# A change to a kernel

A Trainium2 kernel in raw Bass. Each change is traced through the code before it is run; then its result is given, and at the end why.

## The inputs

From the reference program:

~~~python
kernel_name = 'mk_seq_preln_d1_jaxref_r8_4cb5c0'
_drawn_inputs = setup_inputs
def setup_inputs(seed: int=0):
    np.random.seed(seed)
    _w = jnp.asarray
    def _L0_attn_setup():
        import jax, jax.numpy as jnp
        import numpy as np
        HEADS = 16
        DIM_HEAD = 64
        EPS = 1e-08
        key = jax.random.key(seed)
        ks = jax.random.split(key, 5)
        B, N, D = (2, 256, 128)
        inner = HEADS * DIM_HEAD
        return {'x': jax.random.normal(ks[0], (B, N, D), jnp.float32), 'Wq': jax.random.normal(ks[1], (D, inner), jnp.float32) * D ** (-0.5), 'Wkv': jax.random.normal(ks[2], (D, 2 * inner), jnp.float32) * D ** (-0.5), 'Wo': jax.random.normal(ks[3], (inner, D), jnp.float32) * inner ** (-0.5), 'bo': jax.random.normal(ks[4], (D,), jnp.float32) * 0.02}
    _L0_attn_in = _L0_attn_setup()
    def _L0_ffn_setup():
        import jax, jax.numpy as jnp
        import numpy as np
        E, H, I = (8, 128, 64)
        NG, TKG, TOPK = (4, 2, 4)
        SCALE = 2.5
        def _mlp(x, wg, wu, wd):
            return jax.nn.silu(x @ wg) * (x @ wu) @ wd
        key = jax.random.key(seed)
        ks = jax.random.split(key, 8)
        s = 0.02
        return {'hidden_states': jax.random.normal(ks[0], (32, 32, H), jnp.float32), 'gate_w': jax.random.normal(ks[1], (E, H), jnp.float32) * np.float32(np.sqrt(2.0 / H)), 'correction_bias': jnp.zeros((E,), jnp.float32), 'Wg': jax.random.normal(ks[2], (E, H, I), jnp.float32) * s, 'Wu': jax.random.normal(ks[3], (E, H, I), jnp.float32) * s, 'Wd': jax.random.normal(ks[4], (E, I, H), jnp.float32) * s, 'Wg_s': jax.random.normal(ks[5], (H, I), jnp.float32) * s, 'Wu_s': jax.random.normal(ks[6], (H, I), jnp.float32) * s, 'Wd_s': jax.random.normal(ks[7], (I, H), jnp.float32) * s}
    _L0_ffn_in = _L0_ffn_setup()
    _d = {'L0_attn_x': _L0_attn_in['x'], 'L0_attn_Wq': _L0_attn_in['Wq'], 'L0_attn_Wkv': _L0_attn_in['Wkv'], 'L0_attn_Wo': _L0_attn_in['Wo'], 'L0_attn_bo': _L0_attn_in['bo'], 'L0_ffn_gate_w': _L0_ffn_in['gate_w'], 'L0_ffn_correction_bias': _L0_ffn_in['correction_bias'], 'L0_ffn_Wg': _L0_ffn_in['Wg'], 'L0_ffn_Wu': _L0_ffn_in['Wu'], 'L0_ffn_Wd': _L0_ffn_in['Wd'], 'L0_ffn_Wg_s': _L0_ffn_in['Wg_s'], 'L0_ffn_Wu_s': _L0_ffn_in['Wu_s'], 'L0_ffn_Wd_s': _L0_ffn_in['Wd_s']}
    _x0 = _d['L0_attn_x']
    _d['L0_attn_x'] = jax.random.normal(jax.random.fold_in(jax.random.key(seed), 1), (4, 1024, 128), dtype=_x0.dtype)
    del _x0
    return _d
def setup_inputs(seed=0):
    import zlib
    import numpy as np
    out = dict(_drawn_inputs(seed))
    spreads = {'L0_ffn_correction_bias': (0.0, 0.8)}
    factors = {'L0_attn_bo': 2.799,
     'L0_ffn_gate_w': 8.0,
     'L0_ffn_Wg': 8.0,
     'L0_ffn_Wu': 8.0,
     'L0_ffn_Wd': 8.0,
     'L0_ffn_Wg_s': 8.0,
     'L0_ffn_Wu_s': 8.0,
     'L0_ffn_Wd_s': 8.0}
    for name, (base, spread) in spreads.items():
        noise = np.random.default_rng([zlib.crc32(name.encode()), seed]).standard_normal(out[name].shape)
        drawn = base * np.exp(spread * noise) if base else spread * noise
        out[name] = jnp.asarray(drawn.astype(out[name].dtype))
    for name, factor in factors.items():
        out[name] = (out[name] * factor).astype(out[name].dtype)
    return out
~~~

## The kernel

This version passes the check below. Parts that the changes do not touch are left out, as marked.

~~~python
from contextlib import ExitStack
import concourse.bass as bass
from concourse import mybir
from concourse.alu_op_type import AluOpType as ALU
F32 = mybir.dt.float32
F32R = mybir.dt.float32r
ACT = mybir.ActivationFunctionType
AX = mybir.AxisListType
P = 128
BANK = 512
LN_EPS = 1e-5
DEN_EPS = 1e-8
TOPK_EPS = 1e-20
ROUTED_SCALE = 2.5
TOPK, TOP_GROUPS = 4, 2
STEPS = 16
P_SLOTS = 8
PT_SLOTS = 4
LAG_T = 5
LAG_PV = 7
SHARED = {1: ("project", 0), 2: ("q", 0), 4: ("q", 1), 6: ("k", 0), 8: ("k", 1),
          10: ("project", 1), 12: ("v", 0), 14: ("v", 1)}
FILL = {("q", 0): 0, ("q", 1): 1, ("k", 0): 2, ("k", 1): 3, ("v", 0): 4, ("v", 1): 5}
FILLS = len(FILL)
SPLITS = 4
def groups_before(step):
    return sum(1 if s // 2 < 4 else 2 for s in range(step))
GROUPS = groups_before(STEPS)
def at_least(eng, sem, value):
    if isinstance(value, int) and value <= 0:
        return
    eng.wait_ge(sem, value)
def build(nc, x, Wq, Wkv, Wo, bo, gate_wT, bias, Wg, Wu, Wd, Wg_s, Wu_s, Wd_s, out):
    B, N, D = x.shape
    INNER = Wq.shape[1]
    DH = 64
    HP = INNER // P
    PAIRS = B * HP
    TB = N // P
    TILES = B * TB
    E, _, I = Wg.shape
    EI = E * I
    KD = EI // P
    NG = 4
    GS = E // NG
    QSCALE = float(DH) ** -0.5
    HALF = N // 2
    GT = HALF // P
# ... lines 49 to 51 left out
    STACK_DMAS = 12
# ... lines 53 to 55 left out
    with ctx:
        def sb(name, shape, dt=F32):
            return ctx.enter_context(nc.sbuf_tensor(name, shape, dt))
        def pb(name, shape):
            return ctx.enter_context(nc.psum_tensor(name, shape, F32))
        def sem(name):
            return ctx.enter_context(nc.semaphore(name))
        ident = sb("ident", [P, P])
        causal = sb("causal", [P, P])
        earlier = sb("earlier", [P, E, E])
# ... lines 66 to 73 left out
        stream = sb("stream", [P, TILES, D])
        xT = sb("xT", [P, B * N])
        stats = sb("stats", [P, TILES, 6])
# ... lines 77 to 104 left out
        actT = [probs[4 + i][:, 0:(KD + 1) * P] for i in range(2)]
        result = [xcur[i][:, 0:GT * D] for i in range(2)]
# ... lines 107 to 119 left out
        t_ps = [pb(f"t_ps{i}", [P, BANK]) for i in range(2)]
        o_ps = pb("o_ps", [P, BANK])
        m_ps = pb("m_ps", [P, BANK])
        sh_ps = [o_ps, m_ps]
# ... lines 124 to 153 left out
        f_T = sem("f_T")
        f_T_taken = sem("f_T_taken")
        f_logits = sem("f_logits")
        f_scores = sem("f_scores")
# ... lines 158 to 160 left out
        f_up = sem("f_up")
        f_sig = sem("f_sig")
        f_sigw = sem("f_sigw")
        f_silu = sem("f_silu")
        f_act = sem("f_act")
        f_actT = sem("f_actT")
        f_actT_taken = sem("f_actT_taken")
        f_down = sem("f_down")
        f_result = sem("f_result")
        stored = sem("stored")
        block = ctx.enter_context(nc.Block())
        CONST_LOADS = 10
        LOADS = 4
        def half(c):
            return slice(c * HALF, (c + 1) * HALF)
        def tile_cols(t):
            return slice(t * P, (t + 1) * P)
        def all_pairs(eng, pair):
            pair(0, 0, True, False, True)
            with eng.Fori(0, (PAIRS - 2) // 2) as i:
                pair(i * 2 + 1, 1, True, True, True)
                pair(i * 2 + 2, 0, True, True, True)
            pair(PAIRS - 1, 1, True, True, False)
            pair(PAIRS, 0, False, True, False)
        def all_groups(eng, group):
            groups = TILES // GT
            group(-1, 1, False, False, True)
            group(0, 0, True, False, True)
            group(1, 1, True, True, True)
            with eng.Fori(0, (groups - 4) // 2) as i:
                group(i * 2 + 2, 0, True, True, True)
                group(i * 2 + 3, 1, True, True, True)
            group(groups - 2, 0, True, True, True)
            group(groups - 1, 1, True, True, False)
            group(groups, 0, False, True, False)
        def lagging(n, s, lag, cur, prev):
            u = s - lag
            if u >= 0:
                return (n, u, 0) if cur else None
            return (n - 1, u + STEPS, 1) if prev else None
        @block.sync
        def _(sp):
            for b in range(B):
                sp.dma_start(stream[:, b * TB:(b + 1) * TB, :],
                             x_t[:, b * TB:(b + 1) * TB, :]).then_inc(x_loaded[b], 16)
            sp.dma_start(bo_all[:], bo.partition_broadcast(P)).then_inc(w_loaded, 16)
            sp.dma_start(bias_all[:], bias.partition_broadcast(P)).then_inc(w_loaded, 16)
            sp.dma_start(wo[:], Wo_t).then_inc(w_loaded, 16)
            sp.dma_start(wgate[:], gate_wT).then_inc(w_loaded, 16)
            sp.dma_start(wg[:].rearrange("h (e i) -> h e i", e=E),
                         Wg.rearrange("e h i -> h e i")).then_inc(w_loaded, 16)
            sp.dma_start(wu[:].rearrange("h (e i) -> h e i", e=E),
                         Wu.rearrange("e h i -> h e i")).then_inc(w_loaded, 16)
            sp.dma_start(wshared[:, 0:I], Wg_s).then_inc(w_loaded, 16)
            sp.dma_start(wshared[:, I:2 * I], Wu_s).then_inc(w_loaded, 16)
            sp.dma_start(wd[:, 0:KD, :], Wd_t).then_inc(w_loaded, 16)
            sp.dma_start(wd[0:I, KD, :], Wd_s).then_inc(w_loaded, 16)
            def load(parity, c, token):
                sp.dma_start(wcur[parity][:, 0, :], Wq[:, bass.ds(c, P)]).then_inc(pair_loaded[parity], 16)
                sp.dma_start(wcur[parity][:, 1, :], Wkv[:, bass.ds(c, P)]).then_inc(pair_loaded[parity], 16)
                sp.dma_start(wcur[parity][:, 2, :],
                             Wkv[:, INNER:2 * INNER][:, bass.ds(c, P)]).then_inc(pair_loaded[parity], 16)
                sp.dma_start(xcur[parity][:], xT[:, bass.ds(token, N)]).then_inc(pair_loaded[parity], 16)
            def place(m):
                if isinstance(m, int):
                    return m % HP * P, m // HP * N
                return (m & (HP - 1)) * P, ((m >> 3) & (B - 1)) * N
            def stack_q(m, parity):
                for rows, part in ((0, q_high), (DH, q_low)):
                    for h in range(2):
                        sp.dma_start(q_stack[parity][rows:rows + DH, h, :].bitcast(F32),
                                     part[h * DH:(h + 1) * DH, :].bitcast(F32)).then_inc(stacked, 16)
            def stack_k(m, parity):
                for stack, part in ((kh_stack, k_high), (kl_stack, k_low)):
                    for rows in (0, DH):
                        for h in range(2):
                            sp.dma_start(stack[parity][rows:rows + DH, h, :].bitcast(F32),
                                         part[h * DH:(h + 1) * DH, :].bitcast(F32)).then_inc(stacked, 16)
            def prepare(m, parity):
                at_least(sp, low_ready, m * SPLITS + 2)
                stack_q(m, parity)
                at_least(sp, low_ready, m * SPLITS + SPLITS)
                stack_k(m, parity)
            sp.wait_ge(xT_ready, 2 * B)
            for m in range(2):
                load(m, *place(m))
            prepare(0, 0)
            def pair(n, parity, cur, prev, nxt):
                prepare(n + 1, 1 - parity)
                if not isinstance(n, int) or n + 2 < PAIRS:
                    load(parity, *place(n + 2))
            pair(0, 0, True, False, True)
            with sp.Fori(0, (PAIRS - 4) // 2) as i:
                pair(i * 2 + 1, 1, True, True, True)
                pair(i * 2 + 2, 0, True, True, True)
            pair(PAIRS - 3, 1, True, True, True)
            pair(PAIRS - 2, 0, True, True, True)
        @block.gpsimd
        def _(pool):
            nc.gpsimd.memset(ident[:], 0.0)
            nc.gpsimd.memset(causal[:], 1.0)
            nc.gpsimd.memset(earlier[:], 1.0).then_inc(consts_set, 1)
            pool.wait_ge(consts_set, 1)
            nc.gpsimd.affine_select(out=ident[:], in_=ident[:], compare_op=ALU.not_equal, fill=1.0,
                                    base=0, pattern=[[-1, P]], channel_multiplier=1)
            nc.gpsimd.affine_select(out=causal[:], in_=causal[:], compare_op=ALU.is_ge, fill=0.0,
                                    base=0, pattern=[[-1, P]], channel_multiplier=1)
            nc.gpsimd.affine_select(out=earlier[:], in_=earlier[:], compare_op=ALU.is_gt, fill=0.0,
                                    base=0, pattern=[[1, E], [-1, E]],
                                    channel_multiplier=0).then_inc(consts_done, 1)
            pool.wait_ge(w_loaded, CONST_LOADS * 16)
            for b in range(B):
                pool.wait_ge(normed_ready, 2 * b + 2)
                nc.gpsimd.tensor_tensor(
                    stream[:, b * TB:(b + 1) * TB, :], stream[:, b * TB:(b + 1) * TB, :],
                    bo_all[:].unsqueeze(1).to_broadcast([P, TB, D]), ALU.add).then_inc(bo_added, 1)
            def pair(n, parity, cur, prev, nxt):
                if not cur:
                    return
                for s in range(STEPS):
                    t, pr = s // 2, probs[s % P_SLOTS]
                    pool.wait_ge(rden_ready, n * STEPS + s + 1)
                    ins = nc.gpsimd.tensor_tensor(pr[:, 0:P], pr[:, 0:P],
                                                  rden[:, s:s + 1].to_broadcast([P, P]), ALU.mult)
                    if t > 0:
                        ins = nc.gpsimd.tensor_scalar(pr[:, P:(t + 1) * P], pr[:, P:(t + 1) * P],
                                                      rden[:, s:s + 1], 1.0, ALU.mult, ALU.mult)
                    ins.then_inc(scaled, 1)
            all_pairs(pool, pair)
            def weigh(g, par, j):
                n = g * GT + j
                pool.wait_ge(f_sig, n + 1)
                if j == 0:
                    pool.wait_ge(f_weight, g + 1)
                sg = sig[j % 2][:, 0:EI].rearrange("p (e i) -> p e i", e=E)
                nc.gpsimd.tensor_tensor(sg, sg, weight[par][:, j, :].unsqueeze(2).to_broadcast([P, E, I]),
                                        ALU.mult).then_inc(f_sigw, 1)
            with pool.Fori(0, B) as i:
                for par in range(2):
                    for j in range(GT):
                        weigh(i * 2 + par, par, j)
        @block.scalar
        def _(sc):
            sc.wait_ge(var_ready, 1)
            nc.scalar.activation(std[:], var[:], ACT.Sqrt).then_inc(std_ready, 1)
            with sc.Fori(0, B) as b:
                for c in range(2):
                    sc.wait_ge(normed_T, b * 2 + c + 1)
                    nc.scalar.copy(xT[:, bass.ds(b * N + c * HALF, HALF)], t_ps[c][:]).then_inc(xT_ready, 1)
            def take(m, parity, what, c):
                i = FILL[what, c]
                sc.wait_ge(filled, m * FILLS + i + 1)
                if what == "v":
                    if c == 0:
# ... lines 315 to 321 left out
                nc.scalar.activation(high[:, half(c)], m_ps[:], ACT.Copy,
                                     scale=QSCALE if what == "q" else 1.0).then_inc(act_took, 1)
            for what, c in FILL:
                take(0, 0, what, c)
            def exps(n, s):
                t, slot = s // 2, s % P_SLOTS
                if s >= P_SLOTS:
                    at_least(sc, t_ready, n * GROUPS + groups_before(s - P_SLOTS + 1))
                else:
                    at_least(sc, t_ready, (n - 1) * GROUPS + groups_before(s - P_SLOTS + 1 + STEPS))
                sc.wait_ge(max_ready, n * STEPS + s + 1)
                src, dst = s_ps[s % 2], probs[slot]
                if t > 0:
                    nc.scalar.activation(dst[:, 0:t * P], src[:, 0:t * P], ACT.Exp,
                                         bias=neg_max[:, s:s + 1], accum_out=den_left[:, s:s + 1])
                nc.scalar.activation(dst[:, tile_cols(t)], src[:, tile_cols(t)], ACT.Exp,
                                     bias=neg_max[:, s:s + 1]).then_inc(exp_done, 1)
            def take_T(n, u):
                t = u // 2
                at_least(sc, pv_done, n * TB + t - 1)
                for j0 in range(0, t + 1, 4):
                    k = min(4, t + 1 - j0)
                    g = groups_before(u) + j0 // 4
                    sc.wait_ge(t_ready, n * GROUPS + g + 1)
                    nc.scalar.copy(probsT[u % PT_SLOTS][:, j0 * P:(j0 + k) * P],
                                   t_ps[g % 2][:, 0:k * P]).then_inc(t_taken, 1)
            def pair(n, parity, cur, prev, nxt):
                for s in range(STEPS):
                    if cur:
                        exps(n, s)
                    late = lagging(n, s, LAG_T, cur, prev)
                    if late:
                        take_T(late[0], late[1])
                    if s in SHARED and nxt and SHARED[s][0] != "project":
                        take(n + 1, 1 - parity, *SHARED[s])
            all_pairs(sc, pair)
            sc.wait_ge(var_ready, 2)
            nc.scalar.activation(std[:], var[:], ACT.Sqrt).then_inc(std_ready, 1)
            def route_in(g, par):
                sc.wait_ge(f_T, g + 1)
                at_least(sc, f_up, (g - 1) * GT)
                nc.scalar.copy(ffn_T[par], t_ps[0][:]).then_inc(f_T_taken, 1)
                sc.wait_ge(f_logits, g + 1)
                at_least(sc, f_weight, g - 1)
                nc.scalar.activation(scores[par][:].rearrange("p t e -> p (t e)"),
                                     t_ps[1][:, 0:GT * E], ACT.Sigmoid).then_inc(f_scores, 1)
            def expert(g, par, j):
                n, k = g * GT + j, j % 2
                sc.wait_ge(f_up, n + 1)
                at_least(sc, f_silu, n - 1)
                nc.scalar.activation(sig[k][:, 0:EI], s_ps[k][:, 0:EI], ACT.Sigmoid)
                nc.scalar.activation(sig[k][:, EI:EI + I], sh_ps[k][:, 0:I],
                                     ACT.Sigmoid).then_inc(f_sig, 1)
            def expert_T(g, par, j):
                n, k = g * GT + j, j % 2
                at_least(sc, f_down, n - 1)
                sc.wait_ge(f_actT, n + 1)
                nc.scalar.copy(actT[k][:, 0:EI], t_ps[0][:])
                nc.scalar.copy(actT[k][0:I, EI:EI + P], t_ps[1][0:I, 0:P]).then_inc(f_actT_taken, 1)
            def group(g, par, cur, prev, nxt):
                if cur:
                    expert(g, par, 0)
                if prev:
                    expert_T(g - 1, 1 - par, GT - 1)
                if nxt:
                    route_in(g + 1, 1 - par)
                if cur:
                    for j in range(1, GT):
                        expert(g, par, j)
                        expert_T(g, par, j - 1)
                if prev:
                    store(g - 1, 1 - par)
            def store(g, par):
                sc.wait_ge(f_result, g * GT + GT)
                sc.dma_start(out_t[:, bass.ds(g * GT, GT), :],
                             result[par].rearrange("p (t d) -> p t d", d=D)).then_inc(stored, 16)
            all_groups(sc, group)
            sc.wait_ge(stored, TILES // GT * 16)
        @block.vector
        def _(dve):
            links = [0]
            def link(ins):
                links[0] += 1
                ins.then_inc(stat_link, 1)
                dve.wait_ge(stat_link, links[0])
            def spread():
                me, mo = stats[:, :, 1], stats[:, :, 4]
                nc.vector.tensor_tensor(mean2[:], me, mo, ALU.add)
                nc.vector.tensor_tensor(diff[:], me, mo, ALU.subtract)
                link(nc.vector.tensor_tensor(m2[:], stats[:, :, 2], stats[:, :, 5], ALU.add))
                nc.vector.tensor_scalar(mean[:], mean2[:], 0.5, None, ALU.mult)
                link(nc.vector.scalar_tensor_tensor(var[:], diff[:], 0.25, diff[:], ALU.mult, ALU.mult))
                link(nc.vector.scalar_tensor_tensor(var[:], m2[:], 1.0 / D, var[:], ALU.mult, ALU.add))
                nc.vector.tensor_scalar(var[:], var[:], LN_EPS, None, ALU.add).then_inc(var_ready, 1)
            def norm(dst, tile):
                return nc.vector.tensor_scalar(dst, stream[:, bass.ds(tile, 1), :],
                                               mean[:, bass.ds(tile, 1)], rstd[:, bass.ds(tile, 1)],
                                               ALU.subtract, ALU.mult)
            for b in range(B):
                dve.wait_ge(x_loaded[b], 16)
                for t in range(b * TB, (b + 1) * TB):
                    last = nc.vector.bn_stats(stats[:, t, :], stream[:, t, :])
            link(last)
            spread()
            dve.wait_ge(std_ready, 1)
            link(nc.vector.reciprocal(rstd[:], std[:]))
            for b in range(B):
                for c in range(2):
                    if b > 0:
                        dve.wait_ge(normed_T, 2 * b - 1 + c)
                    for t in range(4 * c, 4 * c + 4):
                        tile = b * TB + t
                        last = nc.vector.tensor_scalar(normed[:, t, :], stream[:, tile, :],
                                                       mean[:, tile:tile + 1], rstd[:, tile:tile + 1],
                                                       ALU.subtract, ALU.mult)
                    last.then_inc(normed_ready, 1)
            def low(m, what, c):
                dve.wait_ge(act_took, m * FILLS + FILL[what, c] + 1)
                high, rest = (q_high, q_low) if what == "q" else (k_high, k_low)
                nc.vector.scalar_tensor_tensor(
                    rest[:, half(c)], m_ps[:], QSCALE if what == "q" else 1.0,
                    high[:, half(c)].bitcast(F32), ALU.mult, ALU.subtract).then_inc(low_ready, 1)
            for what, c in FILL:
                if what != "v":
                    low(0, what, c)
            dve.wait_ge(consts_done, 1)
            dve.wait_ge(bo_added, B)
            def row_max(n, s):
                dve.wait_ge(s_ready, n * STEPS + s + 1)
                nc.vector.tensor_reduce(neg_max[:, s:s + 1], s_ps[s % 2][:], AX.X, ALU.max,
                                        negate=True).then_inc(max_ready, 1)
            def diagonal(n, s):
                dve.wait_ge(exp_done, n * STEPS + s + 1)
                blk = probs[s % P_SLOTS][:, tile_cols(s // 2)]
                nc.vector.scalar_tensor_tensor(blk, blk, 1.0, causal[:], ALU.mult, ALU.mult,
                                               accum_out=den_diag[:, s:s + 1]).then_inc(diag_done, 1)
            def denominator(n, s):
                dve.wait_ge(diag_done, n * STEPS + s + 1)
                if s // 2 > 0:
                    ins = nc.vector.tensor_scalar(den[:, s:s + 1], den_left[:, s:s + 1],
# ... lines 462 to 466 left out
            def invert(n, s):
                dve.wait_ge(den_summed, n * STEPS + s + 1)
                nc.vector.reciprocal(rden[:, s:s + 1], den[:, s:s + 1]).then_inc(rden_ready, 1)
            def take_heads(n, par, c):
                dve.wait_ge(pv_done, n * TB + 4 * (c + 1))
                nc.vector.tensor_copy(heads[par][:, half(c)], o_ps[:]).then_inc(o_taken, 1)
            def add(n, c):
                dve.wait_ge(projected, n * 2 + c + 1)
                b = n // HP if isinstance(n, int) else (n >> 3) & (B - 1)
                dst = stream[:, bass.ds(b * TB + 4 * c, 4), :]
                nc.vector.tensor_tensor(dst, m_ps[:].rearrange("p (t d) -> p t d", t=4), dst,
                                        ALU.add).then_inc(added, 1)
            def pair(n, parity, cur, prev, nxt):
                for s in range(STEPS):
                    if cur:
                        row_max(n, s)
                    late = lagging(n, s, 2, cur, prev)
                    if late:
                        denominator(late[0], late[1])
                    late1 = lagging(n, s, 1, cur, prev)
                    if late1:
                        diagonal(late1[0], late1[1])
                    if late:
                        invert(late[0], late[1])
                    if prev and s in (2, 11):
                        add(n - 1, 0 if s == 2 else 1)
                    if nxt and s in (3, 5, 7, 9):
                        low(n + 1, *SHARED[s - 1])
                    if cur and s == 15:
                        take_heads(n, parity, 0)
                    if prev and s == 7:
                        take_heads(n - 1, 1 - parity, 1)
            all_pairs(dve, pair)
            dve.wait_ge(added, 2 * PAIRS)
            for t in range(TILES):
                last = nc.vector.bn_stats(stats[:, t, :], stream[:, t, :])
            link(last)
            spread()
            dve.wait_ge(std_ready, 2)
            link(nc.vector.reciprocal(rstd[:], std[:]))
            def norm_group(g, par):
                at_least(dve, f_T, g - 1)
                for j in range(GT):
                    tile = g * GT + j
                    if isinstance(tile, int):
                        src = stream[:, tile, :]
                        mu, rs = mean[:, tile:tile + 1], rstd[:, tile:tile + 1]
                    else:
                        src = stream[:, bass.ds(tile, 1), :].rearrange("p a d -> p (a d)")
                        mu, rs = mean[:, bass.ds(tile, 1)], rstd[:, bass.ds(tile, 1)]
                    last = nc.vector.tensor_scalar(ffn_in[par][:, j, :], src, mu, rs,
                                                   ALU.subtract, ALU.mult)
                last.then_inc(f_normed, 1)
            def route(g, par):
                ROUTE_LINKS = 15
                count = [0]
                def then(ins):
                    count[0] += 1
                    ins.then_inc(g_link, 1)
                    dve.wait_ge(g_link, g * ROUTE_LINKS + count[0])
                dve.wait_ge(f_scores, g + 1)
                sc_ = scores[par][:]
                then(nc.vector.tensor_tensor(biased[:], sc_,
                                             bias_all[:].unsqueeze(1).to_broadcast([P, GT, E]), ALU.add))
                pairs_ = biased[:].rearrange("p t (g s) -> p t g s", s=GS)
                then(nc.vector.tensor_tensor(group_score[:], pairs_[:, :, :, 0], pairs_[:, :, :, 1],
                                             ALU.add))
                def rank(values, n, tie, above, rank_, before):
                    other = values.unsqueeze(2).to_broadcast([P, GT, n, n])
                    own = values.unsqueeze(3).to_broadcast([P, GT, n, n])
                    nc.vector.tensor_tensor(above[:], other, own, ALU.is_gt)
                    then(nc.vector.tensor_tensor(tie[:], other, own, ALU.is_equal))
                    then(nc.vector.tensor_tensor(tie[:], tie[:],
                                                 before.unsqueeze(1).to_broadcast([P, GT, n, n]),
                                                 ALU.mult))
                    then(nc.vector.tensor_tensor(above[:], above[:], tie[:], ALU.add))
                    then(nc.vector.tensor_reduce(rank_[:], above[:], AX.X, ALU.add))
                rank(group_score[:], NG, tie_g, above_g, rank_g, earlier[:, 0:NG, 0:NG])
                then(nc.vector.tensor_scalar(keep_g[:], rank_g[:], float(TOP_GROUPS), None, ALU.is_lt))
                then(nc.vector.tensor_tensor(choice[:].rearrange("p t (g s) -> p t g s", s=GS), pairs_,
                                             keep_g[:].unsqueeze(3).to_broadcast([P, GT, NG, GS]),
                                             ALU.mult))
                rank(choice[:], E, tie_e, above_e, rank_e, earlier[:])
                then(nc.vector.scalar_tensor_tensor(picked[:], rank_e[:], float(TOPK), sc_, ALU.is_lt,
                                                    ALU.mult))
                then(nc.vector.tensor_reduce(total[:], picked[:], AX.X, ALU.add))
                nc.vector.tensor_scalar(total[:], total[:], TOPK_EPS, None, ALU.add).then_inc(g_link, 1)
                count[0] += 1
                dve.wait_ge(g_link, g * ROUTE_LINKS + count[0])
                assert count[0] == ROUTE_LINKS, count[0]
                nc.vector.reciprocal(rtotal[:], total[:]).then_inc(f_rtotal, 1)
                dve.wait_ge(f_rtotal, g + 1)
                at_least(dve, f_sigw, (g - 1) * GT)
                nc.vector.scalar_tensor_tensor(weight[par][:], picked[:], ROUTED_SCALE,
                                               rtotal[:].unsqueeze(2).to_broadcast([P, GT, E]),
                                               ALU.mult, ALU.mult).then_inc(f_weight, 1)
            def activate(g, par, j):
                n, k = g * GT + j, j % 2
                dve.wait_ge(f_sig, n + 1)
                dve.wait_ge(f_sigw, n + 1)
                at_least(dve, f_actT, n - 1)
                nc.vector.tensor_tensor(act[k][:, 0:EI], s_ps[k][:, 0:EI], sig[k][:, 0:EI], ALU.mult)
                nc.vector.tensor_tensor(act[k][:, EI:EI + I], sh_ps[k][:, 0:I],
                                        sig[k][:, EI:EI + I], ALU.mult).then_inc(f_silu, 1)
                dve.wait_ge(f_silu, n + 1)
                nc.vector.tensor_tensor(act[k][:, 0:EI], s_ps[k][:, EI:2 * EI], act[k][:, 0:EI], ALU.mult)
                nc.vector.tensor_tensor(act[k][:, EI:EI + I], sh_ps[k][:, I:2 * I],
                                        act[k][:, EI:EI + I], ALU.mult).then_inc(f_act, 1)
            def finish(g, par, j):
                n = g * GT + j
                dve.wait_ge(f_down, n + 1)
                if j == 0:
                    at_least(dve, stored, (g - 1) * 16)
                if isinstance(n, int):
                    src = stream[:, n, :]
                else:
                    src = stream[:, bass.ds(n, 1), :].rearrange("p a d -> p (a d)")
                nc.vector.tensor_tensor(result[par][:, tile_cols(j)], t_ps[1][:, P:2 * P], src, ALU.add)\
                    .then_inc(f_result, 1)
            def group(g, par, cur, prev, nxt):
                if cur:
                    activate(g, par, 0)
                if prev:
                    finish(g - 1, 1 - par, GT - 1)
                if nxt:
                    norm_group(g + 1, 1 - par)
                if cur:
                    activate(g, par, 1)
                    finish(g, par, 0)
                if nxt:
                    route(g + 1, 1 - par)
                if cur:
                    for j in range(2, GT):
                        activate(g, par, j)
                        finish(g, par, j - 1)
            all_groups(dve, group)
        @block.tensor
        def _(pe):
            pe.wait_ge(consts_done, 1)
            for b in range(B):
                for c in range(2):
                    pe.wait_ge(normed_ready, 2 * b + c + 1)
                    if b > 0:
                        pe.wait_ge(xT_ready, 2 * b - 1 + c)
                    for j in range(4):
                        last = nc.tensor.transpose(t_ps[c][:, tile_cols(j)], normed[:, 4 * c + j, :],
                                                   ident[:])
                    last.then_inc(normed_T, 1)
            def fill(m, parity, what, c):
                if what == "v":
                    for j in range(4):
                        last = nc.tensor.matmul(m_ps[:, tile_cols(j)], xcur[parity][:, tile_cols(4 * c + j)],
                                                wcur[parity][:, 2, :], start=True, stop=True)
                else:
                    last = nc.tensor.matmul(m_ps[:], wcur[parity][:, 0 if what == "q" else 1, :],
                                            xcur[parity][:, half(c)], start=True, stop=True)
                last.then_inc(filled, 1)
            pe.wait_ge(pair_loaded[0], LOADS * 16)
            for what, c in FILL:
# ... lines 626 to 631 left out
            def scores_of(n, parity, s):
# ... lines 633 to 637 left out
                for c in range(2):
                    nc.tensor.matmul(s_ps[s % 2][:, half(c)], qs, kh_stack[parity][:, h, half(c)],
                                     start=True, stop=False)
                    last = nc.tensor.matmul(s_ps[s % 2][:, half(c)], qs, kl_stack[parity][:, h, half(c)],
                                            start=False, stop=True)
                last.then_inc(s_ready, 1)
            def transposes(n, u):
                pe.wait_ge(scaled, n * STEPS + u + 1)
                t = u // 2
                for j0 in range(0, t + 1, 4):
                    g = groups_before(u) + j0 // 4
                    at_least(pe, t_taken, n * GROUPS + g - 1)
                    for j in range(j0, min(j0 + 4, t + 1)):
                        last = nc.tensor.transpose(t_ps[g % 2][:, tile_cols(j - j0)],
                                                   probs[u % P_SLOTS][:, tile_cols(j)], ident[:])
                    last.then_inc(t_ready, 1)
            def values(n, parity, t):
                pe.wait_ge(t_taken, n * GROUPS + groups_before(2 * t + 2))
# ... lines 656 to 659 left out
                for j in range(t + 1):
                    for h in range(2):
                        last = nc.tensor.matmul(
                            o_ps[h * DH:(h + 1) * DH, tile_cols(t % 4)], v[parity][:, j, h * DH:(h + 1) * DH],
                            probsT[(2 * t + h) % PT_SLOTS][:, tile_cols(j)], start=(j == 0), stop=(j == t))
                last.then_inc(pv_done, 1)
            def project(n, parity, c):
                pe.wait_ge(o_taken, n * 2 + c + 1)
# ... lines 668 to 671 left out
                for j in range(4):
                    last = nc.tensor.matmul(m_ps[:, tile_cols(j)], heads[parity][:, tile_cols(4 * c + j)],
                                            w, start=True, stop=True)
                last.then_inc(projected, 1)
            def shared(n, parity, s, cur, prev, nxt):
                what, c = SHARED[s]
                if what == "project":
                    if not prev:
                        return
                    if c == 0 and cur:
                        pe.wait_ge(act_took, n * FILLS + FILLS)
                    elif c == 0:
                        pe.wait_ge(added, 2 * (n - 1))
                    elif nxt:
                        pe.wait_ge(low_ready, (n + 1) * SPLITS + SPLITS)
                    else:
                        pe.wait_ge(added, 2 * (n - 1) + 1)
                    project(n - 1, 1 - parity, c)
                    return
                if not nxt:
                    return
                i = FILL[what, c]
                if i == 0:
                    before = (n + 1) // 2 if isinstance(n, int) else (n + 1) >> 1
                    pe.wait_ge(pair_loaded[1 - parity], before * LOADS * 16 + LOADS * 16)
                    if prev:
                        pe.wait_ge(added, 2 * (n - 1) + 1)
                    else:
                        pe.wait_ge(act_took, (n + 1) * FILLS)
                elif i < SPLITS:
                    pe.wait_ge(low_ready, (n + 1) * SPLITS + i)
                elif i == SPLITS:
                    pe.wait_ge(low_ready, (n + 1) * SPLITS + SPLITS)
                    at_least(pe, added, 2 * n)
                else:
                    pe.wait_ge(act_took, (n + 1) * FILLS + i)
                fill(n + 1, 1 - parity, what, c)
            def pair(n, parity, cur, prev, nxt):
                for s in range(STEPS):
                    if cur:
                        scores_of(n, parity, s)
                    late = lagging(n, s, LAG_T, cur, prev)
                    if late:
                        transposes(late[0], late[1])
                    late = lagging(n, s, LAG_PV, cur, prev)
                    if late and late[1] % 2 == 1:
                        values(late[0], parity ^ late[2], late[1] // 2)
                    if s in SHARED:
                        shared(n, parity, s, cur, prev, nxt)
            all_pairs(pe, pair)
            def route_in(g, par):
                pe.wait_ge(f_normed, g + 1)
                at_least(pe, f_result, (g - 1) * GT)
                at_least(pe, f_actT_taken, (g - 1) * GT)
                for j in range(GT):
                    last = nc.tensor.transpose(t_ps[0][:, tile_cols(j)], ffn_in[par][:, j, :], ident[:])
                last.then_inc(f_T, 1)
                pe.wait_ge(f_T_taken, g + 1)
                for j in range(GT):
                    last = nc.tensor.matmul(t_ps[1][:, j * E:(j + 1) * E], ffn_T[par][:, tile_cols(j)],
                                            wgate[:], start=True, stop=True)
                last.then_inc(f_logits, 1)
            def up(g, par, j):
                n, k = g * GT + j, j % 2
                at_least(pe, f_act, n - 1)
                hT = ffn_T[par][:, tile_cols(j)]
                nc.tensor.matmul(s_ps[k][:, 0:EI], hT, wg[:], start=True, stop=True)
                nc.tensor.matmul(s_ps[k][:, EI:2 * EI], hT, wu[:], start=True, stop=True)
                nc.tensor.matmul(sh_ps[k][:, 0:2 * I], hT, wshared[:], start=True,
                                 stop=True).then_inc(f_up, 1)
            def down(g, j, scored):
                n, k = g * GT + j, j % 2
                pe.wait_ge(f_act, n + 1)
                at_least(pe, f_actT_taken, n)
                at_least(pe, f_result, n)
                at_least(pe, f_scores, scored)
                for b in range(KD):
                    nc.tensor.transpose(t_ps[0][:, tile_cols(b)], act[k][:, tile_cols(b)], ident[:])
                nc.tensor.transpose(t_ps[1][0:I, 0:P], act[k][:, EI:EI + I], ident[:])\
                    .then_inc(f_actT, 1)
                pe.wait_ge(f_actT_taken, n + 1)
                for b in range(KD):
                    nc.tensor.matmul(t_ps[1][:, P:2 * P], actT[k][:, tile_cols(b)], wd[:, b, :],
                                     start=(b == 0), stop=False)
                nc.tensor.matmul(t_ps[1][:, P:2 * P], actT[k][0:I, EI:EI + P], wd[0:I, KD, :],
                                 start=False, stop=True).then_inc(f_down, 1)
            def group(g, par, cur, prev, nxt):
                if cur:
                    up(g, par, 0)
                if prev:
                    down(g - 1, GT - 1, g + 1 if cur else g)
                if nxt:
                    route_in(g + 1, 1 - par)
                if cur:
                    for j in range(1, GT):
                        up(g, par, j)
                        down(g, j - 1, g + 2 if nxt else g + 1)
            all_groups(pe, group)
_INS = ["L0_attn_x", "L0_attn_Wq", "L0_attn_Wkv", "L0_attn_Wo", "L0_attn_bo", "L0_ffn_gate_w",
        "L0_ffn_correction_bias", "L0_ffn_Wg", "L0_ffn_Wu", "L0_ffn_Wd", "L0_ffn_Wg_s",
        "L0_ffn_Wu_s", "L0_ffn_Wd_s"]
def kernel(**inputs):
    import concourse.bacc as bacc
    import numpy as np
    from concourse.bass_utils import run_bass_kernel_spmd
    nc = bacc.Bacc("TRN2", target_bir_lowering=False, num_devices=1)
    arrays, args = {}, []
    for name in _INS:
# ... lines 780 to 784 left out
        args.append(nc.dram_tensor(f"in_{name}", a.shape, mybir.dt.from_np(a.dtype),
                                   kind="ExternalInput").ap())
    out = nc.dram_tensor("out", inputs["L0_attn_x"].shape, F32, kind="ExternalOutput").ap()
# ... lines 788 to 791 left out
~~~

## The check

Each version is built for the chip and then run in the instruction-level simulator with its race detector on. The run must end, and the outputs must be finite and agree with the reference within bounds. A version can fail by a data race, a semaphore race, a deadlock, NaN or inf, wrong values, a read of memory that it has not written, or a refusal by the build. The simulator fills memory that was never written with NaN and refuses most reads of bytes that still belong to an earlier tile.

## Change 1, to the kernel above

~~~diff
--- before.py
+++ after.py
@@ -17,7 +17,9 @@
 P_SLOTS = 8
 PT_SLOTS = 4
 LAG_T = 5
+LAG_COPY = 4
 LAG_PV = 7
+LAG_DOWN = 2
 SHARED = {1: ("project", 0), 2: ("q", 0), 4: ("q", 1), 6: ("k", 0), 8: ("k", 1),
           10: ("project", 1), 12: ("v", 0), 14: ("v", 1)}
 FILL = {("q", 0): 0, ("q", 1): 1, ("k", 0): 2, ("k", 1): 3, ("v", 0): 4, ("v", 1): 5}
@@ -193,6 +195,10 @@
             group(groups - 2, 0, True, True, True)
             group(groups - 1, 1, True, True, False)
             group(groups, 0, False, True, False)
+        def before(g, j, cur, prev):
+            if j >= LAG_DOWN:
+                return (g, j - LAG_DOWN) if cur else None
+            return (g - 1, j - LAG_DOWN + GT) if prev else None
         def lagging(n, s, lag, cur, prev):
             u = s - lag
             if u >= 0:
@@ -349,7 +355,7 @@
                 for s in range(STEPS):
                     if cur:
                         exps(n, s)
-                    late = lagging(n, s, LAG_T, cur, prev)
+                    late = lagging(n, s, LAG_COPY, cur, prev)
                     if late:
                         take_T(late[0], late[1])
                     if s in SHARED and nxt and SHARED[s][0] != "project":
@@ -357,40 +363,45 @@
             all_pairs(sc, pair)
             sc.wait_ge(var_ready, 2)
             nc.scalar.activation(std[:], var[:], ACT.Sqrt).then_inc(std_ready, 1)
-            def route_in(g, par):
+            def route_copy(g, par):
                 sc.wait_ge(f_T, g + 1)
                 at_least(sc, f_up, (g - 1) * GT)
                 nc.scalar.copy(ffn_T[par], t_ps[0][:]).then_inc(f_T_taken, 1)
+            def route_score(g, par):
                 sc.wait_ge(f_logits, g + 1)
                 at_least(sc, f_weight, g - 1)
                 nc.scalar.activation(scores[par][:].rearrange("p t e -> p (t e)"),
                                      t_ps[1][:, 0:GT * E], ACT.Sigmoid).then_inc(f_scores, 1)
-            def expert(g, par, j):
+            def expert(g, j):
                 n, k = g * GT + j, j % 2
                 sc.wait_ge(f_up, n + 1)
                 at_least(sc, f_silu, n - 1)
                 nc.scalar.activation(sig[k][:, 0:EI], s_ps[k][:, 0:EI], ACT.Sigmoid)
                 nc.scalar.activation(sig[k][:, EI:EI + I], sh_ps[k][:, 0:I],
                                      ACT.Sigmoid).then_inc(f_sig, 1)
-            def expert_T(g, par, j):
+            def expert_T(g, j):
                 n, k = g * GT + j, j % 2
                 at_least(sc, f_down, n - 1)
                 sc.wait_ge(f_actT, n + 1)
                 nc.scalar.copy(actT[k][:, 0:EI], t_ps[0][:])
-                nc.scalar.copy(actT[k][0:I, EI:EI + P], t_ps[1][0:I, 0:P]).then_inc(f_actT_taken, 1)
+                nc.scalar.copy(actT[k][0:I, EI:EI + P], sh_ps[k][0:I, 2 * I:2 * I + P])\
+                    .then_inc(f_actT_taken, 1)
             def group(g, par, cur, prev, nxt):
-                if cur:
-                    expert(g, par, 0)
-                if prev:
-                    expert_T(g - 1, 1 - par, GT - 1)
-                if nxt:
-                    route_in(g + 1, 1 - par)
-                if cur:
-                    for j in range(1, GT):
-                        expert(g, par, j)
-                        expert_T(g, par, j - 1)
-                if prev:
-                    store(g - 1, 1 - par)
+                if not cur and nxt:
+                    route_copy(g + 1, 1 - par)
+                    route_score(g + 1, 1 - par)
+                for j in range(GT):
+                    late = before(g, j, cur, prev)
+                    if late:
+                        expert_T(*late)
+                    if cur:
+                        expert(g, j)
+                    if cur and nxt and j == 1:
+                        route_copy(g + 1, 1 - par)
+                    if cur and nxt and j == 2:
+                        route_score(g + 1, 1 - par)
+                    if prev and j == 2:
+                        store(g - 1, 1 - par)
             def store(g, par):
                 sc.wait_ge(f_result, g * GT + GT)
                 sc.dma_start(out_t[:, bass.ds(g * GT, GT), :],
@@ -417,10 +428,13 @@
                 return nc.vector.tensor_scalar(dst, stream[:, bass.ds(tile, 1), :],
                                                mean[:, bass.ds(tile, 1)], rstd[:, bass.ds(tile, 1)],
                                                ALU.subtract, ALU.mult)
+            def statistics(tiles):
+                for t in tiles:
+                    last = nc.vector.bn_stats(stats[:, t, :], stream[:, t, :])
+                return last
             for b in range(B):
                 dve.wait_ge(x_loaded[b], 16)
-                for t in range(b * TB, (b + 1) * TB):
-                    last = nc.vector.bn_stats(stats[:, t, :], stream[:, t, :])
+                last = statistics(range(b * TB, (b + 1) * TB))
             link(last)
             spread()
             dve.wait_ge(std_ready, 1)
@@ -492,15 +506,15 @@
                         add(n - 1, 0 if s == 2 else 1)
                     if nxt and s in (3, 5, 7, 9):
                         low(n + 1, *SHARED[s - 1])
+                    if cur and not nxt and s < 3 * TB // 2:
+                        statistics(range(2 * s, 2 * s + 2))
                     if cur and s == 15:
                         take_heads(n, parity, 0)
                     if prev and s == 7:
                         take_heads(n - 1, 1 - parity, 1)
             all_pairs(dve, pair)
             dve.wait_ge(added, 2 * PAIRS)
-            for t in range(TILES):
-                last = nc.vector.bn_stats(stats[:, t, :], stream[:, t, :])
-            link(last)
+            link(statistics(range(TILES - TB, TILES)))
             spread()
             dve.wait_ge(std_ready, 2)
             link(nc.vector.reciprocal(rstd[:], std[:]))
@@ -560,7 +574,7 @@
                 nc.vector.scalar_tensor_tensor(weight[par][:], picked[:], ROUTED_SCALE,
                                                rtotal[:].unsqueeze(2).to_broadcast([P, GT, E]),
                                                ALU.mult, ALU.mult).then_inc(f_weight, 1)
-            def activate(g, par, j):
+            def activate(g, j):
                 n, k = g * GT + j, j % 2
                 dve.wait_ge(f_sig, n + 1)
                 dve.wait_ge(f_sigw, n + 1)
@@ -584,21 +598,19 @@
                 nc.vector.tensor_tensor(result[par][:, tile_cols(j)], t_ps[1][:, P:2 * P], src, ALU.add)\
                     .then_inc(f_result, 1)
             def group(g, par, cur, prev, nxt):
-                if cur:
-                    activate(g, par, 0)
-                if prev:
-                    finish(g - 1, 1 - par, GT - 1)
-                if nxt:
+                if not cur and nxt:
                     norm_group(g + 1, 1 - par)
-                if cur:
-                    activate(g, par, 1)
-                    finish(g, par, 0)
-                if nxt:
                     route(g + 1, 1 - par)
-                if cur:
-                    for j in range(2, GT):
-                        activate(g, par, j)
-                        finish(g, par, j - 1)
+                for j in range(GT):
+                    late = before(g, j, cur, prev)
+                    if late:
+                        finish(late[0], par if late[0] is g else 1 - par, late[1])
+                    if cur:
+                        activate(g, j)
+                    if cur and nxt and j == 0:
+                        norm_group(g + 1, 1 - par)
+                    if cur and nxt and j == 2:
+                        route(g + 1, 1 - par)
             all_groups(dve, group)
         @block.tensor
         def _(pe):
@@ -719,53 +731,65 @@
                     if s in SHARED:
                         shared(n, parity, s, cur, prev, nxt)
             all_pairs(pe, pair)
-            def route_in(g, par):
+            def route_T(g, par):
                 pe.wait_ge(f_normed, g + 1)
-                at_least(pe, f_result, (g - 1) * GT)
                 at_least(pe, f_actT_taken, (g - 1) * GT)
                 for j in range(GT):
                     last = nc.tensor.transpose(t_ps[0][:, tile_cols(j)], ffn_in[par][:, j, :], ident[:])
                 last.then_inc(f_T, 1)
+            def route_logits(g, par):
                 pe.wait_ge(f_T_taken, g + 1)
+                at_least(pe, f_result, (g - 1) * GT)
                 for j in range(GT):
                     last = nc.tensor.matmul(t_ps[1][:, j * E:(j + 1) * E], ffn_T[par][:, tile_cols(j)],
                                             wgate[:], start=True, stop=True)
                 last.then_inc(f_logits, 1)
             def up(g, par, j):
                 n, k = g * GT + j, j % 2
+                if j == 0:
+                    pe.wait_ge(f_T_taken, g + 1)
                 at_least(pe, f_act, n - 1)
                 hT = ffn_T[par][:, tile_cols(j)]
                 nc.tensor.matmul(s_ps[k][:, 0:EI], hT, wg[:], start=True, stop=True)
                 nc.tensor.matmul(s_ps[k][:, EI:2 * EI], hT, wu[:], start=True, stop=True)
+                at_least(pe, f_actT_taken, n - 1)
                 nc.tensor.matmul(sh_ps[k][:, 0:2 * I], hT, wshared[:], start=True,
                                  stop=True).then_inc(f_up, 1)
-            def down(g, j, scored):
+            def act_T(g, j, routed):
                 n, k = g * GT + j, j % 2
                 pe.wait_ge(f_act, n + 1)
                 at_least(pe, f_actT_taken, n)
+                at_least(pe, f_T_taken, routed)
+                for b in range(KD):
+                    nc.tensor.transpose(t_ps[0][:, tile_cols(b)], act[k][:, tile_cols(b)], ident[:])
+                nc.tensor.transpose(sh_ps[k][0:I, 2 * I:2 * I + P], act[k][:, EI:EI + I], ident[:])\
+                    .then_inc(f_actT, 1)
+            def down(g, j, scored):
+                n, k = g * GT + j, j % 2
+                pe.wait_ge(f_actT_taken, n + 1)
                 at_least(pe, f_result, n)
                 at_least(pe, f_scores, scored)
-                for b in range(KD):
-                    nc.tensor.transpose(t_ps[0][:, tile_cols(b)], act[k][:, tile_cols(b)], ident[:])
-                nc.tensor.transpose(t_ps[1][0:I, 0:P], act[k][:, EI:EI + I], ident[:])\
-                    .then_inc(f_actT, 1)
-                pe.wait_ge(f_actT_taken, n + 1)
                 for b in range(KD):
                     nc.tensor.matmul(t_ps[1][:, P:2 * P], actT[k][:, tile_cols(b)], wd[:, b, :],
                                      start=(b == 0), stop=False)
                 nc.tensor.matmul(t_ps[1][:, P:2 * P], actT[k][0:I, EI:EI + P], wd[0:I, KD, :],
                                  start=False, stop=True).then_inc(f_down, 1)
             def group(g, par, cur, prev, nxt):
-                if cur:
-                    up(g, par, 0)
-                if prev:
-                    down(g - 1, GT - 1, g + 1 if cur else g)
-                if nxt:
-                    route_in(g + 1, 1 - par)
-                if cur:
-                    for j in range(1, GT):
+                if not cur and nxt:
+                    route_T(g + 1, 1 - par)
+                    route_logits(g + 1, 1 - par)
+                for j in range(GT):
+                    late = before(g, j, cur, prev)
+                    if late:
+                        act_T(*late, g + 2 if (nxt and j >= 2) else g + 1 if cur else g)
+                    if cur:
                         up(g, par, j)
-                        down(g, j - 1, g + 2 if nxt else g + 1)
+                    if late:
+                        down(*late, g + 2 if (nxt and j >= 3) else g + 1 if cur else g)
+                    if cur and nxt and j == 1:
+                        route_T(g + 1, 1 - par)
+                    if cur and nxt and j == 2:
+                        route_logits(g + 1, 1 - par)
             all_groups(pe, group)
 _INS = ["L0_attn_x", "L0_attn_Wq", "L0_attn_Wkv", "L0_attn_Wo", "L0_attn_bo", "L0_ffn_gate_w",
         "L0_ffn_correction_bias", "L0_ffn_Wg", "L0_ffn_Wu", "L0_ffn_Wd", "L0_ffn_Wg_s",
~~~

### Trace

**Step 1. The diff in order.**
- New constants `LAG_COPY = 4` and `LAG_DOWN = 2`.
- `before(g, j, cur, prev)`: with GT=4, j=0,1 give (g-1,2) and (g-1,3); j=2,3 give (g,0) and (g,1).
- Scalar `pair`: `take_T` lags 4 instead of 5 (t_ps, probsT, t_taken).
- Scalar feed-forward: `route_in` is split into `route_copy` (t_ps[0], ffn_T) and `route_score` (t_ps[1]). `expert_T` reads `sh_ps[k][0:I, 2 * I:2 * I + P]`. New group order.
- Vector: `statistics` runs for tiles 0..23 inside the last pair; new group order for finish, activate, norm_group and route.
- Tensor: `route_T`/`route_logits` split, `act_T`/`down` split, a moved `f_result` wait, new waits in `up`, new group order.

Sizes: B=4, TB=8, TILES=32, GT=4, 8 groups, EI=512, KD=4, I=64. t_ps[0], t_ps[1], o_ps and m_ps are one bank each.

**Step 2. Does the shorter copy lag deadlock?** ACT at step s runs `take_T(s-4)`, which needs PE's `transposes(s-4)` at PE step s+1.
- PE needs `t_taken` for its group two back. At PE step s the previous unit's copy is at ACT step s-2.
- `values` for u=s-7 needs the copy from ACT step s-3.
- `take(v,0)` at ACT step 12 follows take_T(8), hence PE step 13; PE waits for it at step 14. `take(q,0)` at ACT step 2 needs PE step 3; its `low` feeds PE step 4.
- `pv_done >= n*TB+t-1` needs values(t-2) at PE step 2t+4, and ACT is at step 2t+4 or later. PE reaches that step without this copy.
- In the last pair, s=0..3 cover u=12..15.

The waits of `scores_of` are partly left out, so nothing is claimed about them. The printed waits make no cycle.

**Step 3. Are the early statistics taken on final data?** `cur and not nxt` holds only for n=31. With s<12, tiles 2s and 2s+1 cover 0..23, batches 0 to 2. Those are changed by `add(n, c)` for n up to 23. At pair 31 the adds in progress are for n=30, which touch tiles 24..31. PE waited on `added` for the old adds and DVE then waited on PE's results, so they have completed. The last eight tiles follow `dve.wait_ge(added, 2 * PAIRS)`, and `link(...)` on their last instruction comes much later on the same queue than the early ones. Every stats tile is rewritten once.

**Step 4. Does `before` give the right indices and parity?** In group 0 with prev False, j=0,1 give None. In group 8, j=0,1 give (7,2) and (7,3), then None, and `store(7)` follows at j=2. `late[0] is g` compares the same object returned for the current group, and a fresh g-1 for the previous one, so the parity is right both for integers and for loop values. `before` inside `shared` is a local name of that function.

**Step 5. The new transpose target, sh_ps[k] columns 128..255.** It fits the 512-column bank, and an fp32 transpose into PSUM is legal. `act_T(n)` waits `f_act >= n+1`, after both engines' reads of sh_ps[k] for n. ACT reads after `f_actT`. `up(n+2)` waits `f_actT_taken >= n+1` before its sh_ps write. Two uses of that bank by different engines are therefore separated, even though their columns are disjoint.

**Step 6. t_ps[0].** `route_T(g+1)` at j=1 waits `f_actT_taken >= 4g`, and the last preceding act_T is n=4g-1, so the count matches. `act_T(g,0)` at j=2 waits `f_T_taken >= g+2`, covering route_copy. ffn_T's old content was used by group g-1, and `f_up >= 4g` covers it. No access to this bank is left open.

**Step 7. t_ps[1]: is each write after the last reader?** Take group 1, with nxt True.
- PE j=0: down(0,2), n=2. PE j=1: down(0,3), n=3.
- PE j=2: act_T(1,0), up(1,2), then down(1,0) with n=4, writing `t_ps[1][:, P:2 * P]` and raising f_down to 5. Next comes `route_logits(2)`.
- route_logits(2) waits `f_T_taken >= 3` and `at_least(pe, f_result, (g - 1) * GT)`, which is f_result >= 4.
- f_result=4 is finish(0,3), n=3. The reader of the data just written is finish(1,0), n=4, which raises f_result to 5.

In the old order route_in followed down(g-1, 3), so 4g was the exact count. The new order puts one more `down` in front of the logits, while the count is unchanged.

**Step 8. Does anything else order logits(2) after finish(1,0)?** On DVE at j=2, `finish` is first: it waits `f_down >= 5`, then reads `t_ps[1][:, P:2 * P]`. On PE, the waits between are f_act >= 5 (activate(1,0), earlier than finish), f_actT_taken >= 5 (ACT), f_result >= 4, f_scores >= 2 and f_T_taken >= 3. None follows finish(1,0). So once down(1,0) completes, DVE's read of columns 128..255 and PE's writes of columns 0..31 are both free to run. The matmul waits are already met, so PE issues four matmuls right behind.

The columns are disjoint; is that enough? The Trainium skill's PSUM page says no: two engines in one bank and quadrant at once collide, whatever the addresses, and must be guarded by bank. Both accesses span all 128 partitions.

**Step 9. A second pair in the same bank.** ACT's `route_score(2)` reads `t_ps[1][:, 0:GT * E]` after f_logits=3. DVE's finish(1,0) read is not ordered with it either; that same page counts reads against reads too. The first occurrence is group 0: down(0,0) sets f_down=1, and `at_least(pe, f_result, 0)` is no wait at all before logits(1).

**Step 10. Remaining places.** `down` at j=3 waits f_scores >= g+2 and f_result >= n, so it follows the logits' reader. `route(g+1)` on DVE at j=2 needs scores from ACT j=2 and logits from PE j=2, neither of which waits on it. `finish(g,0)` needs `stored >= (g-1)*16`, and store(g-2) was issued in the previous group. `norm_group`, sig, act and actT reuse waits keep matching counts. No cycle appears, and the values would be correct if the accesses did not collide.

**Step 11. Weighing.** The run should get through attention. In the feed-forward, `route_logits(g+1)` starts behind `down(g,0)` without waiting for `finish(g,0)` on bank t_ps[1], already in group 0 and in every group with nxt. That is an unordered PE-write/DVE-read bank conflict. No deadlock or wrong index competes with it. The forecast is a data race; the doubt that remains is whether the detector reports disjoint columns of one bank.

Verdict before the run: it fails with a data race (chance of passing: 13 in 100).

### Result

The version failed with a data race.

~~~text
PsumBankConflict: PSUM bank conflict (core 0): DVE READ(t_ps1) and the earlier PE WRITE(t_ps1) both use PSUM bank 5, partitions 0-31, and nothing orders them: the earlier instruction is PE instruction #7363 and engine DVE is only synchronized with PE instructions through #7359.
Prior Instruction I-4963 :  PE Matmult out=[dt.float32@t_ps1_set+24:[[512, 128], [1, 8]]] in=[dt.float32@wgate_set:[[8, 128], [1, 8]], dt.float32@probsT3_set+384:[[1024, 128], [1, 128]]] start_tensor_calc=True stop_tensor_calc=True tile_size=(128, 128) tile_position=(0, 0)  update:S[f_logits]++1
Current Instruction I-2664 : DVE TensorTensor wait:S[f_down]>=1 out=[dt.float32@xcur0_set:[[1024, 128], [1, 128]]] in=[dt.float32@t_ps1_set+128:[[512, 128], [1, 128]], dt.float32@stream_set:[[4096, 128], [1, 128]]] op=AluOpType.add  update:S[f_result]++1
~~~

## Trying a fix

Steps 7 and 8 found it, here in group 0: PE #7363 writes `t_ps1` for `f_logits`, while the DVE add behind `S[f_down]>=1` reads column 128 onward of bank 5. The `f_result` wait needs `(g - 1) * GT + 1`; that also cures step 9's pair.

~~~diff
--- before.py
+++ after.py
@@ -740,5 +740,5 @@
             def route_logits(g, par):
                 pe.wait_ge(f_T_taken, g + 1)
-                at_least(pe, f_result, (g - 1) * GT)
+                at_least(pe, f_result, (g - 1) * GT + 1)
                 for j in range(GT):
                     last = nc.tensor.matmul(t_ps[1][:, j * E:(j + 1) * E], ffn_T[par][:, tile_cols(j)],
~~~

For logits of group 1 the wait becomes `f_result >= 1`, which is `finish(0, 0)`; its `down` precedes the logits on PE, and DVE reaches that finish without the new scores, so no cycle forms. `route_score` follows `f_logits`, so its read is ordered too. For g=0 the value is -3, no wait. A later bank conflict that this stop hid is the remaining risk, but the counts of the other feed-forward banks match. Chance of passing: 91 in 100.

The patched version failed with a semaphore race.

~~~text
SemaphoreRace: DVE (I-3331) waits for semaphore $150 stored >= 96, which can be met by Activation (I-1661) (incremented it to 96) and also by Activation (I-1695) (incremented it to 112): on hardware the wait may pass after either.
~~~

### A second try, on top of the first

The bank fault is gone, and a second fault of change 1 that it hid shows. DVE's wait for `stored >= 96` is that of `finish(7, 0)`; 96 is `store(5)`, 112 is `store(6)`. Change 1 moved the store to j=2, where in group 7 only `f_result >= 28`, from `finish(6, 3)`, gates `store(6)`. Nothing orders that DMA's increments after the wait or after those of `store(5)`. In the old order `store(6)` followed `expert_T(7, 2)`, whose transposes came behind a `down` that waited for `finish(7, 0)`. Groups with `nxt` are ordered through `route_score` and the first patch; group 7 has none. A repair must hold `store(g - 1)` until `finish(g, 0)` has passed its wait: `f_result >= g * GT + 1` when `cur`. Merely moving it to j=3 would not supply this.

~~~diff
--- before.py
+++ after.py
@@ -402,4 +402,6 @@
                         route_score(g + 1, 1 - par)
                     if prev and j == 2:
+                        if cur:
+                            sc.wait_ge(f_result, g * GT + 1)
                         store(g - 1, 1 - par)
             def store(g, par):
~~~

In group 7 the new wait is `f_result >= 29`, raised only after DVE's wait for 96, so the increment to 112 follows it. `finish(g, 0)` needs `store(g - 2)`, issued one group earlier, and `expert_T(g, 0)`, which precedes the new wait on ACT; no cycle forms. Group 8 skips it, so 33 is never asked for. The remaining risk is a further fault at the tail that both stops hid. Chance of passing: 92 in 100.

The patched version passed the check.

The runs confirm both causes, each patch after a failure of its own; the patched version was not run on a chip. It cures both faults, and gives up the overlap of the logits, and of the DMA, with `finish(g, 0)`. "only `f_result >= 28`" is false: ACT there also passes `f_actT >= 29`, `f_silu >= 29` and `f_up >= 31`, none raised after `finish(7, 0)`. "A repair must hold" is too strict: a wait on ACT for `stored >= (g - 1) * 16` before `store(g - 1)` would order its increments after the counted ones, which is safe as well.

## Why change 1 failed

The rule of the first fault is in the Trainium skill's PSUM page: two engines may not use one bank and quadrant at once, whatever the columns. Before the change the logits came ahead of `down(g, 0)`, which then waited for the scores.

For the second, a wait for a count tolerates an increment that it did not count if that increment is ordered after the wait or after the increments that were counted. The last early store was ordered after neither. The skill's DMA page gives the reason: a DMA's engines finish independently, so two DMAs in flight can fill one count together. `finish(7, 0)` could then overwrite `result[par]` while `store(5)` still read it.

On a chip. The page reports a collision error and wrong reads, so a chip can be harmed too when the accesses overlap.

The trace in hindsight. Steps 7 to 9 decided the first fault, and the first run settled the doubt about disjoint columns. Step 9's pair, ACT's read against DVE's, was not reported; the first patch orders it as well.

Step 10 is false in "the values would be correct if the accesses did not collide". In change 1, `store(g-1)` at ACT j=2 had no wait that follows `finish(g,0)`, so its increments could help to meet the wait meant for `store(g-2)`. The old order had `expert_T(g, 2)` ahead of the store, which needed `f_result >= 4g+2`. The second run confirmed this for the one group that the first patch left open, and the patched version orders it.

Step 2 left `scores_of` open; no run reported a fault there.

To carry over. When a PE block is moved past another that writes the same PSUM bank, recount the wait on that bank's last reader, even for disjoint columns. When a DMA store is moved earlier, check for each wait on the same semaphore that does not count it that its increments are ordered after that wait or after the increments that the wait counts.
